# Alternative operand forms for the row gathers in pairs 5 to 12 of the recommendation kernel

A Trainium2 kernel in Tile, reviewed for correctness before it was run.

## The reference

~~~python
import numpy as np
import jax
import jax.numpy as jnp
def _softmax(x, axis=-1):
    return jax.nn.softmax(x, axis=axis)
def _gelu(x):
    return jax.nn.gelu(x, approximate=True)
def _silu(x):
    return jax.nn.silu(x)
def _sigmoid(x):
    return jax.nn.sigmoid(x)
def _layernorm(x, axis=-1, eps=1e-5):
    m = jnp.mean(x, axis=axis, keepdims=True)
    v = jnp.var(x, axis=axis, keepdims=True)
    return (x - m) / jnp.sqrt(v + eps)
def _scatter_add(tgt, idx, src, axis=0):
    return tgt.at[idx].add(src)
def _segment_sum(src, seg, n):
    return jax.ops.segment_sum(src, seg, n)
kernel_name = 'mk_rec_standalone_d1_rec_7086f9'
def setup_inputs(seed: int = 0):
    np.random.seed(seed)
    _w = jnp.asarray
    def _rec_inputs():
        import jax
        import jax.numpy as jnp
        _rk = jax.random.key(seed)
        r_batch_user = jnp.stack([jax.random.randint(jax.random.fold_in(jax.random.fold_in(_rk, 1), 0), (16384,), 18, 99999, jnp.int32), jax.random.randint(jax.random.fold_in(jax.random.fold_in(_rk, 1), 1), (16384,), 0, 99995, jnp.int32), jax.random.randint(jax.random.fold_in(jax.random.fold_in(_rk, 1), 2), (16384,), 0, 99985, jnp.int32), jax.random.randint(jax.random.fold_in(jax.random.fold_in(_rk, 1), 3), (16384,), 4, 99995, jnp.int32), jax.random.randint(jax.random.fold_in(jax.random.fold_in(_rk, 1), 4), (16384,), 6, 99990, jnp.int32), jax.random.randint(jax.random.fold_in(jax.random.fold_in(_rk, 1), 5), (16384,), 6, 100000, jnp.int32), jax.random.randint(jax.random.fold_in(jax.random.fold_in(_rk, 1), 6), (16384,), 12, 99990, jnp.int32), jax.random.randint(jax.random.fold_in(jax.random.fold_in(_rk, 1), 7), (16384,), 2, 99999, jnp.int32), jax.random.randint(jax.random.fold_in(jax.random.fold_in(_rk, 1), 8), (16384,), 1, 99986, jnp.int32), jax.random.randint(jax.random.fold_in(jax.random.fold_in(_rk, 1), 9), (16384,), 14, 99993, jnp.int32), jax.random.randint(jax.random.fold_in(jax.random.fold_in(_rk, 1), 10), (16384,), 13, 99999, jnp.int32), jax.random.randint(jax.random.fold_in(jax.random.fold_in(_rk, 1), 11), (16384,), 5, 99957, jnp.int32), jax.random.randint(jax.random.fold_in(jax.random.fold_in(_rk, 1), 12), (16384,), 1, 100001, jnp.int32), jax.random.randint(jax.random.fold_in(jax.random.fold_in(_rk, 1), 13), (16384,), 12, 99995, jnp.int32), jax.random.randint(jax.random.fold_in(jax.random.fold_in(_rk, 1), 14), (16384,), 13, 100001, jnp.int32), jax.random.randint(jax.random.fold_in(jax.random.fold_in(_rk, 1), 15), (16384,), 30, 99998, jnp.int32), jax.random.randint(jax.random.fold_in(jax.random.fold_in(_rk, 1), 16), (16384,), 18, 100001, jnp.int32), jax.random.randint(jax.random.fold_in(jax.random.fold_in(_rk, 1), 17), (16384,), 12, 100000, jnp.int32), jax.random.randint(jax.random.fold_in(jax.random.fold_in(_rk, 1), 18), (16384,), 1, 99997, jnp.int32), jax.random.randint(jax.random.fold_in(jax.random.fold_in(_rk, 1), 19), (16384,), 8, 100001, jnp.int32), jax.random.randint(jax.random.fold_in(jax.random.fold_in(_rk, 1), 20), (16384,), 12, 100000, jnp.int32), jax.random.randint(jax.random.fold_in(jax.random.fold_in(_rk, 1), 21), (16384,), 37, 99995, jnp.int32), jax.random.randint(jax.random.fold_in(jax.random.fold_in(_rk, 1), 22), (16384,), 7, 99989, jnp.int32), jax.random.randint(jax.random.fold_in(jax.random.fold_in(_rk, 1), 23), (16384,), 0, 100000, jnp.int32), jax.random.randint(jax.random.fold_in(jax.random.fold_in(_rk, 1), 24), (16384,), 9, 99998, jnp.int32), jax.random.randint(jax.random.fold_in(jax.random.fold_in(_rk, 1), 25), (16384,), 6, 99989, jnp.int32), jax.random.randint(jax.random.fold_in(jax.random.fold_in(_rk, 1), 26), (16384,), 5, 99998, jnp.int32), jax.random.randint(jax.random.fold_in(jax.random.fold_in(_rk, 1), 27), (16384,), 5, 99996, jnp.int32), jax.random.randint(jax.random.fold_in(jax.random.fold_in(_rk, 1), 28), (16384,), 6, 99984, jnp.int32), jax.random.randint(jax.random.fold_in(jax.random.fold_in(_rk, 1), 29), (16384,), 19, 99963, jnp.int32), jax.random.randint(jax.random.fold_in(jax.random.fold_in(_rk, 1), 30), (16384,), 3, 99967, jnp.int32), jax.random.randint(jax.random.fold_in(jax.random.fold_in(_rk, 1), 31), (16384,), 44, 99980, jnp.int32), jax.random.randint(jax.random.fold_in(jax.random.fold_in(_rk, 1), 32), (16384,), 6, 99998, jnp.int32), jax.random.randint(jax.random.fold_in(jax.random.fold_in(_rk, 1), 33), (16384,), 29, 99988, jnp.int32), jax.random.randint(jax.random.fold_in(jax.random.fold_in(_rk, 1), 34), (16384,), 52, 99996, jnp.int32), jax.random.randint(jax.random.fold_in(jax.random.fold_in(_rk, 1), 35), (16384,), 27, 100001, jnp.int32), jax.random.randint(jax.random.fold_in(jax.random.fold_in(_rk, 1), 36), (16384,), 0, 99997, jnp.int32), jax.random.randint(jax.random.fold_in(jax.random.fold_in(_rk, 1), 37), (16384,), 7, 99980, jnp.int32), jax.random.randint(jax.random.fold_in(jax.random.fold_in(_rk, 1), 38), (16384,), 9, 99998, jnp.int32), jax.random.randint(jax.random.fold_in(jax.random.fold_in(_rk, 1), 39), (16384,), 21, 99998, jnp.int32), jax.random.randint(jax.random.fold_in(jax.random.fold_in(_rk, 1), 40), (16384,), 0, 99994, jnp.int32), jax.random.randint(jax.random.fold_in(jax.random.fold_in(_rk, 1), 41), (16384,), 3, 99997, jnp.int32), jax.random.randint(jax.random.fold_in(jax.random.fold_in(_rk, 1), 42), (16384,), 8, 99991, jnp.int32), jax.random.randint(jax.random.fold_in(jax.random.fold_in(_rk, 1), 43), (16384,), 19, 99987, jnp.int32), jax.random.randint(jax.random.fold_in(jax.random.fold_in(_rk, 1), 44), (16384,), 20, 99994, jnp.int32), jax.random.randint(jax.random.fold_in(jax.random.fold_in(_rk, 1), 45), (16384,), 22, 99981, jnp.int32), jax.random.randint(jax.random.fold_in(jax.random.fold_in(_rk, 1), 46), (16384,), 12, 99991, jnp.int32), jax.random.randint(jax.random.fold_in(jax.random.fold_in(_rk, 1), 47), (16384,), 4, 99984, jnp.int32), jax.random.randint(jax.random.fold_in(jax.random.fold_in(_rk, 1), 48), (16384,), 20, 99995, jnp.int32), jax.random.randint(jax.random.fold_in(jax.random.fold_in(_rk, 1), 49), (16384,), 22, 100001, jnp.int32), jax.random.randint(jax.random.fold_in(jax.random.fold_in(_rk, 1), 50), (16384,), 2, 99996, jnp.int32), jax.random.randint(jax.random.fold_in(jax.random.fold_in(_rk, 1), 51), (16384,), 14, 99985, jnp.int32), jax.random.randint(jax.random.fold_in(jax.random.fold_in(_rk, 1), 52), (16384,), 4, 99996, jnp.int32), jax.random.randint(jax.random.fold_in(jax.random.fold_in(_rk, 1), 53), (16384,), 9, 99978, jnp.int32), jax.random.randint(jax.random.fold_in(jax.random.fold_in(_rk, 1), 54), (16384,), 7, 99994, jnp.int32), jax.random.randint(jax.random.fold_in(jax.random.fold_in(_rk, 1), 55), (16384,), 20, 99984, jnp.int32), jax.random.randint(jax.random.fold_in(jax.random.fold_in(_rk, 1), 56), (16384,), 23, 99994, jnp.int32), jax.random.randint(jax.random.fold_in(jax.random.fold_in(_rk, 1), 57), (16384,), 6, 99993, jnp.int32), jax.random.randint(jax.random.fold_in(jax.random.fold_in(_rk, 1), 58), (16384,), 22, 99991, jnp.int32), jax.random.randint(jax.random.fold_in(jax.random.fold_in(_rk, 1), 59), (16384,), 3, 99995, jnp.int32), jax.random.randint(jax.random.fold_in(jax.random.fold_in(_rk, 1), 60), (16384,), 9, 99988, jnp.int32), jax.random.randint(jax.random.fold_in(jax.random.fold_in(_rk, 1), 61), (16384,), 4, 99991, jnp.int32), jax.random.randint(jax.random.fold_in(jax.random.fold_in(_rk, 1), 62), (16384,), 13, 99992, jnp.int32), jax.random.randint(jax.random.fold_in(jax.random.fold_in(_rk, 1), 63), (16384,), 17, 99981, jnp.int32), jax.random.randint(jax.random.fold_in(jax.random.fold_in(_rk, 1), 64), (16384,), 5, 99997, jnp.int32), jax.random.randint(jax.random.fold_in(jax.random.fold_in(_rk, 1), 65), (16384,), 12, 99990, jnp.int32), jax.random.randint(jax.random.fold_in(jax.random.fold_in(_rk, 1), 66), (16384,), 46, 99984, jnp.int32), jax.random.randint(jax.random.fold_in(jax.random.fold_in(_rk, 1), 67), (16384,), 9, 99960, jnp.int32), jax.random.randint(jax.random.fold_in(jax.random.fold_in(_rk, 1), 68), (16384,), 26, 99988, jnp.int32)], axis=1)
        r_batch_label = jax.random.randint(jax.random.fold_in(_rk, 2), (16384, 1), 1, 99989, jnp.int32)
        return r_batch_user, r_batch_label
    r_batch_user, r_batch_label = _rec_inputs()
    def _L0_rec_setup():
        import jax, jax.numpy as jnp
        import numpy as np
        ITEM_NUM = 100000
        E = 96
        FG = [20, 20, 10, 10, 2, 2, 2, 1, 1, 1]
        F = sum(FG)
        G = len(FG)
        B = 8192
        EPS_DICE = 1e-09
        EPS_BN = 1e-05
        def _bn_eval(x, eps):
            return x * (1.0 / np.sqrt(1.0 + eps))
        def _dice(x, alpha, eps):
            p = jax.nn.sigmoid(_bn_eval(x, eps))
            return (alpha * (1.0 - p) + p) * x
        def _forward(batch_user, batch_label, emb, W1, b1, a1, W2, b2, W3, b3, Wf1, bf1, af1, Wf2, bf2, af2, Wf3, bf3, window):
            u = emb[batch_user]
            ql = emb[batch_label[:, 0]]
            q = jnp.broadcast_to(ql[:, None, :], u.shape)
            z = jnp.concatenate([q, u, q - u, q * u], axis=-1)
            h = _dice(z @ W1 + b1, a1, EPS_DICE)
            h = h @ W2 + b2
            att = h @ W3 + b3
            eff = (batch_user < ITEM_NUM)[..., None]
            pre = jnp.where(eff, u * att, 0.0)
            pooled = jnp.einsum('gf,bfe->bge', window, pre).reshape(u.shape[0], G * E)
            x = jnp.concatenate([pooled, ql], axis=-1)
            h = _dice(_bn_eval(x @ Wf1 + bf1, EPS_BN), af1, EPS_DICE)
            h = _dice(_bn_eval(h @ Wf2 + bf2, EPS_BN), af2, EPS_DICE)
            return h @ Wf3 + bf3
        key = jax.random.key(seed)
        k = jax.random.split(key, 16)
        def xav(kk, shape):
            return jax.random.normal(kk, shape, jnp.float32) * np.sqrt(2.0 / (shape[0] + shape[1]))
        emb = jax.random.normal(k[0], (ITEM_NUM + 1, E), jnp.float32) * 0.0001
        W1 = xav(k[1], (4 * E, 64))
        b1 = jnp.zeros((64,), jnp.float32)
        a1 = jax.random.uniform(k[2], (64,), jnp.float32)
        W2 = xav(k[3], (64, 16))
        b2 = jnp.zeros((16,), jnp.float32)
        W3 = xav(k[4], (16, 1))
        b3 = jnp.zeros((1,), jnp.float32)
        Wf1 = xav(k[5], ((G + 1) * E, 200))
        bf1 = jnp.zeros((200,), jnp.float32)
        af1 = jax.random.uniform(k[6], (200,), jnp.float32)
        Wf2 = xav(k[7], (200, 80))
        bf2 = jnp.zeros((80,), jnp.float32)
        af2 = jax.random.uniform(k[8], (80,), jnp.float32)
        Wf3 = xav(k[9], (80, 1))
        bf3 = jnp.zeros((1,), jnp.float32)
        wm = np.zeros((G, F), np.float32)
        s = 0
        for i, f in enumerate(FG):
            wm[i, s:s + f] = 1.0
            s += f
        window = jnp.asarray(wm)
        batch_user = jax.random.randint(k[10], (B, F), 0, ITEM_NUM + 1)
        batch_label = jax.random.randint(k[11], (B, 1), 0, ITEM_NUM)
        return dict(batch_user=batch_user, batch_label=batch_label, emb=emb, W1=W1, b1=b1, a1=a1, W2=W2, b2=b2, W3=W3, b3=b3, Wf1=Wf1, bf1=bf1, af1=af1, Wf2=Wf2, bf2=bf2, af2=af2, Wf3=Wf3, bf3=bf3, window=window)
    _L0_rec_all = _L0_rec_setup()
    _L0_rec_in = {k: v for k, v in _L0_rec_all.items() if k in ('emb', 'W1', 'b1', 'a1', 'W2', 'b2', 'W3', 'b3', 'Wf1', 'bf1', 'af1', 'Wf2', 'bf2', 'af2', 'Wf3', 'bf3', 'window', )}
    del _L0_rec_all
    return {
        "r_batch_user": r_batch_user,
        "r_batch_label": r_batch_label,
        "L0_rec_emb": _L0_rec_in["emb"],
        "L0_rec_W1": _L0_rec_in["W1"],
        "L0_rec_b1": _L0_rec_in["b1"],
        "L0_rec_a1": _L0_rec_in["a1"],
        "L0_rec_W2": _L0_rec_in["W2"],
        "L0_rec_b2": _L0_rec_in["b2"],
        "L0_rec_W3": _L0_rec_in["W3"],
        "L0_rec_b3": _L0_rec_in["b3"],
        "L0_rec_Wf1": _L0_rec_in["Wf1"],
        "L0_rec_bf1": _L0_rec_in["bf1"],
        "L0_rec_af1": _L0_rec_in["af1"],
        "L0_rec_Wf2": _L0_rec_in["Wf2"],
        "L0_rec_bf2": _L0_rec_in["bf2"],
        "L0_rec_af2": _L0_rec_in["af2"],
        "L0_rec_Wf3": _L0_rec_in["Wf3"],
        "L0_rec_bf3": _L0_rec_in["bf3"],
        "L0_rec_window": _L0_rec_in["window"],
    }
def reference(r_batch_user, r_batch_label, L0_rec_emb, L0_rec_W1, L0_rec_b1, L0_rec_a1, L0_rec_W2, L0_rec_b2, L0_rec_W3, L0_rec_b3, L0_rec_Wf1, L0_rec_bf1, L0_rec_af1, L0_rec_Wf2, L0_rec_bf2, L0_rec_af2, L0_rec_Wf3, L0_rec_bf3, L0_rec_window):
    import jax
    import jax.numpy as jnp
    def _L0_rec_ref(batch_user, batch_label, emb, W1, b1, a1, W2, b2, W3, b3, Wf1, bf1, af1, Wf2, bf2, af2, Wf3, bf3, window):
        import jax, jax.numpy as jnp
        import numpy as np
        ITEM_NUM = 100000
        E = 96
        FG = [20, 20, 10, 10, 2, 2, 2, 1, 1, 1]
        F = sum(FG)
        G = len(FG)
        B = 8192
        EPS_DICE = 1e-09
        EPS_BN = 1e-05
        def _bn_eval(x, eps):
            return x * (1.0 / np.sqrt(1.0 + eps))
        def _dice(x, alpha, eps):
            p = jax.nn.sigmoid(_bn_eval(x, eps))
            return (alpha * (1.0 - p) + p) * x
        def _forward(batch_user, batch_label, emb, W1, b1, a1, W2, b2, W3, b3, Wf1, bf1, af1, Wf2, bf2, af2, Wf3, bf3, window):
            u = emb[batch_user]
            ql = emb[batch_label[:, 0]]
            q = jnp.broadcast_to(ql[:, None, :], u.shape)
            z = jnp.concatenate([q, u, q - u, q * u], axis=-1)
            h = _dice(z @ W1 + b1, a1, EPS_DICE)
            h = h @ W2 + b2
            att = h @ W3 + b3
            eff = (batch_user < ITEM_NUM)[..., None]
            pre = jnp.where(eff, u * att, 0.0)
            pooled = jnp.einsum('gf,bfe->bge', window, pre).reshape(u.shape[0], G * E)
            x = jnp.concatenate([pooled, ql], axis=-1)
            h = _dice(_bn_eval(x @ Wf1 + bf1, EPS_BN), af1, EPS_DICE)
            h = _dice(_bn_eval(h @ Wf2 + bf2, EPS_BN), af2, EPS_DICE)
            return h @ Wf3 + bf3
        return _forward(batch_user, batch_label, emb, W1, b1, a1, W2, b2, W3, b3, Wf1, bf1, af1, Wf2, bf2, af2, Wf3, bf3, window)
    y = _L0_rec_ref(r_batch_user, r_batch_label, L0_rec_emb, L0_rec_W1, L0_rec_b1, L0_rec_a1, L0_rec_W2, L0_rec_b2, L0_rec_W3, L0_rec_b3, L0_rec_Wf1, L0_rec_bf1, L0_rec_af1, L0_rec_Wf2, L0_rec_bf2, L0_rec_af2, L0_rec_Wf3, L0_rec_bf3, L0_rec_window)
    return y
~~~

## The kernel before

This version passed the check below.

~~~python
from contextlib import ExitStack
import numpy as np
import concourse.bass as bass
import concourse.tile as tile
from concourse import mybir
from concourse._compat import with_exitstack
from concourse.masks import make_identity
F32 = mybir.dt.float32
I32 = mybir.dt.int32
AF = mybir.ActivationFunctionType
ALU = mybir.AluOpType
PSUM = bass.MemoryType.PSUM
P = 128
B, F, E, G = 16384, 69, 96, 10
ITEM_NUM = 100000
H1, H2 = 64, 16
D1, D2 = 200, 80
DH = D1 // 2
BLK = 512
NBLK = B // BLK
FM = 64
NTAIL = F - FM
NS = BLK // FM
NMAIN = BLK // NS
NCH = NMAIN + NTAIL
NQ = BLK // P
NT = NCH * 4
NCOL = NT + NQ
NPAIR = NBLK * NCH // 2
S_DICE = float(1.0 / np.sqrt(1.0 + 1e-9))
S_BN = float(1.0 / np.sqrt(1.0 + 1e-5))
POOL_LAG = 8
NIDS = 4
EARLY = 20
CLOSE = 8
class Pack:
    def __init__(self, **shapes):
        self.places, self.width = {}, 0
        for name, (row, n, m) in shapes.items():
            self.places[name] = slice(row, row + n), slice(self.width, self.width + m)
            self.width += m
    def of(self, tile, name):
        p, c = self.places[name]
        return tile[p, c]
    def fill(self, **values):
        t = np.zeros((P, self.width), np.float32)
        for name, v in values.items():
            p, c = self.places[name]
            t[p, c] = v
        return t
NEAR = Pack(
    W1=(0, E, 4 * H1),
    b1=(E, 1, H1),
    a1=(0, P, 1),
    W2T=(0, H2, 2 * H1),
    W3=(0, H2, 1),
    b2=(0, H2, 1),
    b3=(0, P, 1),
    wtile=(0, P, 2 * G),
)
FAR = Pack(
    wrow=(0, E, NTAIL * G),
    Wf1=(0, E, (G + 1) * D1),
    Wf2=(0, DH, 2 * D2),
    Wf3=(0, D2, 1),
    bf1=(0, DH, 2),
    af1=(0, DH, 2),
    bf2=(0, D2, 1),
    af2=(0, D2, 1),
    bf3=(0, P, 1),
)
@with_exitstack
def rec_kernel(
    ctx: ExitStack,
    tc: tile.TileContext,
    idx0: bass.AP,
    idx: bass.AP,
    emb: bass.AP,
    rows: bass.AP,
    near: bass.AP,
    far: bass.AP,
    out: bass.AP,
):
    nc = tc.nc
    const = ctx.enter_context(tc.tile_pool(name="const", bufs=1))
    ipool = ctx.enter_context(tc.tile_pool(name="ipool", bufs=2))
    upool = ctx.enter_context(tc.tile_pool(name="upool", bufs=14))
    tpool = ctx.enter_context(tc.tile_pool(name="tpool", bufs=4))
    ypool = ctx.enter_context(tc.tile_pool(name="ypool", bufs=6))
    rpool = ctx.enter_context(tc.tile_pool(name="rpool", bufs=2))
    bpool = ctx.enter_context(tc.tile_pool(name="bpool", bufs=2))
    xpool = ctx.enter_context(tc.tile_pool(name="xpool", bufs=1))
    def by_field(ap):
        return ap.rearrange("e (s o) -> e s o", o=1).to_broadcast([ap.shape[0], NS, FM])
    ids = {0: const.tile([P, NCOL], I32, name="ids0")}
    nc.sync.dma_start(out=ids[0], in_=idx0)
    def load_ids(n):
        t = ipool.tile([P, NIDS, NCOL], I32, tag="ids", name=f"ids{n}")
        nc.sync.dma_start(out=t.rearrange("p b n -> p (b n)"), in_=idx[(n - 1) // NIDS])
        for k in range(NIDS):
            ids[n + k] = t[:, k, :]
    wn = const.tile([P, NEAR.width], F32, name="wn")
    nc.sync.dma_start(out=wn, in_=near)
    wf = const.tile([P, FAR.width], F32, name="wf")
    nc.sync.dma_start(out=wf, in_=far)
    ident = const.tile([P, P], F32, name="ident")
    make_identity(nc, ident)
    w1 = NEAR.of(wn, "W1").rearrange("e (k h) -> e k h", h=H1)
    Cq = const.tile([E + 1, H1], F32, name="Cq")
    nc.vector.tensor_add(Cq[0:E, :], w1[:, 0, :], w1[:, 2, :])
    nc.vector.tensor_copy(Cq[E : E + 1], NEAR.of(wn, "b1"))
    Wp = w1[:, 3, :]
    As = [const.tile([P, NMAIN // 4, H1], F32, name=f"A{i}") for i in range(2)]
    nc.vector.tensor_sub(As[0][0:E, 0, :], w1[:, 1, :], w1[:, 2, :])
    nc.vector.tensor_copy(As[0][0:E, 1:, :], As[0][0:E, 0:1, :].to_broadcast([E, NMAIN // 4 - 1, H1]))
    nc.vector.tensor_copy(As[1][0:E], As[0][0:E])
    A = As[0][0:E, 0, :]
    uTs = [[const.tile([P, 512], F32, name=f"uT{v}_{i}") for i in range(3)] for v in range(4)]
    def ones():
        for i in range(3):
            for v in range(4):
                nc.vector.tensor_copy(
                    uTs[v][i][E:P, :].rearrange("e (s f) -> e s f", f=FM),
                    by_field(ident[E:P, E + v * NS : E + (v + 1) * NS]),
                )
    qTs = []
    for i in range(2):
        t = const.tile([E + 1, BLK], F32, name=f"qT{i}")
        nc.vector.memset(t[E : E + 1, :], 1.0)
        qTs.append(t)
    a1c = NEAR.of(wn, "a1")
    na1c = const.tile([P, 1], F32, name="na1c")
    nc.vector.tensor_scalar(na1c, a1c, -1.0, 1.0, ALU.mult, ALU.add)
    w3 = NEAR.of(wn, "W3")
    w3b = const.tile([H2, E], F32, name="w3b")
    nc.vector.tensor_copy(w3b, w3.to_broadcast([H2, E]))
    b2m = const.tile([H2, P], F32, name="b2m")
    nc.vector.tensor_copy(b2m, NEAR.of(wn, "b2").to_broadcast([H2, P]))
    v2 = const.tile([P, 32], F32, name="v2")
    nc.vector.memset(v2, 0.0)
    vrep = const.tile([P, E], F32, name="vrep")
    bb = const.tile([P, 1], F32, name="bb")
    R = NEAR.of(wn, "wtile")
    wr = FAR.of(wf, "wrow").rearrange("e (f g) -> e f g", g=G)
    wf1 = FAR.of(wf, "Wf1").rearrange("e (k n) -> e k n", n=D1)
    wf2 = FAR.of(wf, "Wf2").rearrange("e (k n) -> e k n", n=D2)
    wf3 = FAR.of(wf, "Wf3")
    bf1c = [FAR.of(wf, "bf1")[:, i : i + 1] for i in range(2)]
    af1c = [FAR.of(wf, "af1")[:, i : i + 1] for i in range(2)]
    bf2c = FAR.of(wf, "bf2")
    af2c = FAR.of(wf, "af2")
    bf3c = FAR.of(wf, "bf3")
    res = const.tile([P, NBLK * NQ], F32, name="res")
    def dice_weights(b, a, name):
        sb, sa, sna = (const.tile(list(b.shape), F32, name=f"{name}_{k}") for k in range(3))
        nc.vector.tensor_scalar_mul(sb, b, S_BN * S_DICE)
        nc.vector.tensor_scalar_mul(sa, a, S_BN)
        nc.vector.tensor_scalar(sna, a, -S_BN, S_BN, ALU.mult, ALU.add)
        return sb, sa, sna
    dice1 = [dice_weights(b, a, f"dice1_{i}") for i, (b, a) in enumerate(zip(bf1c, af1c))]
    dice2 = dice_weights(bf2c, af2c, "dice2")
    with tc.tile_pool(name="prep_ps", bufs=1, space=PSUM) as pps:
        pv = pps.tile([P, E], F32, name="pv")
        nc.tensor.matmul(pv, NEAR.of(wn, "W2T"), w3b, start=True, stop=True)
        nc.vector.tensor_copy(vrep, pv)
        for i in range(2):
            nc.vector.tensor_copy(v2[i * H1 : (i + 1) * H1, i : i + 1], pv[i * H1 : (i + 1) * H1, 0:1])
        pb = pps.tile([P, 1], F32, name="pb")
        nc.tensor.matmul(pb, b2m, w3, start=True, stop=True)
        nc.vector.tensor_add(bb, pb, NEAR.of(wn, "b3"))
    ps_tr = ctx.enter_context(tc.tile_pool(name="ps_tr", bufs=2, space=PSUM))
    ps_h = ctx.enter_context(tc.tile_pool(name="ps_h", bufs=2, space=PSUM))
    ps_x = ctx.enter_context(tc.tile_pool(name="ps_x", bufs=2, space=PSUM))
    ps_acc = ctx.enter_context(tc.tile_pool(name="ps_acc", bufs=1, space=PSUM))
    ps_m = ctx.enter_context(tc.tile_pool(name="ps_m", bufs=1, space=PSUM))
    V = const.tile([E, NTAIL, D1], F32, name="V")
    def tail_weights(f):
        nc.vector.tensor_scalar_mul(V[:, f, :], wf1[:, 0, :], wr[:, f, 0:1])
        for g in range(1, G):
            nc.vector.scalar_tensor_tensor(
                V[:, f, :], wf1[:, g, :], wr[:, f, g : g + 1], V[:, f, :], ALU.mult, ALU.add
            )
    def gather(table, dst, index):
        nc.gpsimd.indirect_dma_start(
            out=dst,
            out_offset=None,
            in_=table,
            in_offset=bass.IndirectOffsetOnAxis(ap=index, axis=0),
        )
    def chunk(c):
        n, k = divmod(c, NCH)
        if n == NBLK - 1 and k >= EARLY:
            k = NMAIN + k - EARLY if k < EARLY + NTAIL else k - NTAIL
        return n, k
    def head_gather(n):
        q = bpool.tile([P, NQ, E], F32, tag="q", name=f"q{n}")
        for k in range(NQ):
            gather(emb, q[:, k, :], ids[n][:, NT + k : NT + k + 1])
        return q
    def head_turn(n, q):
        pq = ps_x.tile([E, BLK], F32, tag="x", name=f"pq{n}")
        for k in range(NQ):
            nc.tensor.transpose(pq[:, k * P : (k + 1) * P], q[:, k, :], ident)
        nc.vector.tensor_copy(qTs[n % 2][0:E, 0:BLK], pq)
    def head_rows(n):
        for h in range(2):
            pc = ps_x.tile([P, NMAIN // 8, H1], F32, tag="x", name=f"pc{n}_{h}")
            for k in range(NMAIN // 8):
                x = (h * NMAIN // 8 + k) * 4 * NS
                nc.tensor.matmul(pc[E:P, k, :], qTs[n % 2][:, x : x + 4 * NS], Cq, start=True, stop=True)
            nc.scalar.copy(As[n % 2][E:P, h * NMAIN // 8 : (h + 1) * NMAIN // 8, :], pc[E:P])
    turns = [0] * 4
    def room(k):
        v = k % 4 if k < NMAIN else turns.index(min(turns))
        turns[v] += 1
        return uTs[v][turns[v] % len(uTs[v])]
    def fetch(i, between=None):
        u = upool.tile([P, 8, E], F32, tag="u", name=f"u{i}")
        uT = []
        quT = tpool.tile([E, 2, 512], F32, tag="quT", name=f"quT{i}")
        for j in range(2):
            if j == 1 and between:
                between()
            n, k = chunk(2 * i + j)
            ptr = ps_tr.tile([E, 512], F32, tag="tr", name=f"ptr{i}_{j}")
            for t in range(4):
                gather(rows, u[:, 4 * j + t, :], ids[n][:, 4 * k + t : 4 * k + t + 1])
                nc.tensor.transpose(ptr[:, t * P : (t + 1) * P], u[:, 4 * j + t, :], ident)
            q = qTs[n % 2][0:E]
            if k < NMAIN:
                nc.vector.tensor_tensor(
                    quT[:, j, :].rearrange("e (s f) -> e s f", f=FM),
                    ptr.rearrange("e (s f) -> e s f", f=FM),
                    by_field(q[:, k * NS : (k + 1) * NS]),
                    ALU.mult,
                )
            else:
                nc.vector.tensor_tensor(quT[:, j, :], ptr, q[:, 0:BLK], ALU.mult)
            uT.append(room(k))
            nc.scalar.copy(uT[j][0:E], ptr)
        return u, uT, quT
    def hidden(i, uT, quT):
        ph = ps_h.tile([P, 512], F32, tag="h", name=f"ph{i}")
        places = [chunk(2 * i + j) for j in range(2)]
        sums = [ph[j * H1 : (j + 1) * H1, :] for j in range(2)]
        for (n, k), p in zip(places, sums):
            if k >= NMAIN:
                nc.tensor.matmul(p, Cq, qTs[n % 2], start=True, stop=False)
        for j, ((n, k), p) in enumerate(zip(places, sums)):
            if k < NMAIN:
                nc.tensor.matmul(p, As[n % 2][:, k // 4, :], uT[j], start=True, stop=False)
            else:
                nc.tensor.matmul(p, A, uT[j][0:E], start=False, stop=False)
        for j, p in enumerate(sums):
            nc.tensor.matmul(p, Wp, quT[:, j, :], start=False, stop=True)
        y = ypool.tile([P, 512], F32, tag="y", name=f"y{i}")
        nc.scalar.activation(y, ph, AF.Sigmoid, scale=S_DICE)
        nc.scalar.activation(y, y, AF.Identity, bias=a1c, scale=na1c)
        nc.vector.tensor_mul(y, ph, y)
        return y
    def attend_rows(b, n):
        pr = ps_x.tile([P, 512], F32, tag="x", name=f"prow{b}")[0 : 32 * n]
        for k in range(n):
            nc.tensor.matmul(pr[32 * k : 32 * (k + 1), :], v2, ys[b + k], start=True, stop=True)
        row = rpool.tile([P, 512], F32, tag="row", name=f"row{b}")[0 : 32 * n]
        nc.scalar.copy(row, pr)
        bands[b] = row
    def attend_tail(i, j, y, uT):
        n, k = chunk(2 * i + j)
        pa = ps_x.tile([E, 512], F32, tag="x", name=f"pa{i}_{j}")
        nc.tensor.matmul(pa, vrep[j * H1 : (j + 1) * H1, :], y[j * H1 : (j + 1) * H1, :], start=True, stop=True)
        nc.vector.scalar_tensor_tensor(pres[n][:, k - NMAIN, :], pa, bb[0:E], uT[j][0:E], ALU.add, ALU.mult)
    def spread(b, n):
        row = bands.pop(b)
        pt = ps_x.tile([P, 4, n, 32], F32, tag="x", name=f"patt{b}")
        for t in range(4):
            nc.tensor.transpose(
                pt[:, t].rearrange("p k j -> p (k j)"), row[:, t * P : (t + 1) * P], ident[0 : 32 * n, 0 : 32 * n]
            )
        rw = rpool.tile([P, 16, 2, 2 * G], F32, tag="rw", name=f"rw{b}")[:, 0 : 4 * n]
        for j in range(2):
            nc.vector.scalar_tensor_tensor(
                rw[:, :, j, :],
                pt.rearrange("p t k j -> p (t k) j")[:, :, j : j + 1].to_broadcast([P, 4 * n, 2 * G]),
                bb,
                R.rearrange("p (o g) -> p o g", o=1).to_broadcast([P, 4 * n, 2 * G]),
                ALU.add,
                ALU.mult,
            )
        for k in range(n):
            rws[b + k] = rw[:, k::n]
            ys.pop(b + k)
    def pool(i):
        u, rw = us.pop(i), rws.pop(i)
        todo = [(j, *chunk(2 * i + j)) for j in range(2)]
        todo = [(j, n, k) for j, n, k in todo if k < NMAIN]
        if not todo:
            return
        pa = ps_acc.tile([E, 2, NS, G], F32, tag="acc", name=f"acc{i}")
        for j, n, k in todo:
            for t in range(4):
                nc.tensor.matmul(
                    pa[:, j, 2 * t : 2 * t + 2, :].rearrange("e n g -> e (n g)"),
                    u[:, 4 * j + t, :],
                    rw[:, t, j, :],
                    start=True,
                    stop=True,
                )
        if len(todo) == 2:
            _, n, k = todo[0]
            nc.vector.tensor_copy(
                pooled[n][:, :, k * NS : (k + 2) * NS].rearrange("e g s -> e s g"),
                pa.rearrange("e j s g -> e (j s) g"),
            )
        else:
            j, n, k = todo[0]
            nc.vector.tensor_copy(
                pooled[n][:, :, k * NS : (k + 1) * NS].rearrange("e g s -> e s g"), pa[:, j]
            )
    def dice(x, g, p, b, weights):
        sb, sa, sna = weights
        nc.scalar.activation(g, p, AF.Sigmoid, bias=sb, scale=S_BN * S_DICE)
        nc.scalar.activation(g, g, AF.Identity, bias=sa, scale=sna)
        nc.vector.scalar_tensor_tensor(x, p, b, g, ALU.add, ALU.mult)
    KTOP = G + 1 + NTAIL
    def top1(n, cols, h, part, p1):
        if part == 0:
            banks, tag = (ps_h, "h") if n == NBLK - 1 and cols.start >= BLK // 2 and h == 1 else (ps_m, "m")
            p1 = banks.tile([DH, BLK], F32, tag=tag, name=f"p1_{n}_{h}_{cols.start}")[:, cols]
        for k in range(part * KTOP // 4, (part + 1) * KTOP // 4):
            if k < NTAIL:
                w, x = V[:, k], pres[n][:, k, cols]
            elif k == NTAIL:
                w, x = wf1[:, G], qTs[n % 2][0:E, cols]
            else:
                w, x = wf1[:, k - NTAIL - 1], pooled[n][:, k - NTAIL - 1, cols]
            nc.tensor.matmul(p1, w[:, h * DH : (h + 1) * DH], x, start=(k == 0), stop=(k == KTOP - 1))
        if part < 3:
            return p1
        g1 = xpool.tile([DH, BLK], F32, tag="g1", name=f"g1_{n}_{h}_{cols.start}")[:, cols]
        dice(x1s[n][:, h, cols], g1, p1, bf1c[h], dice1[h])
    def top2(n, cols):
        x2 = xpool.tile([D2, BLK], F32, tag="x2", name=f"x2_{n}_{cols.start}")[:, cols]
        g2 = xpool.tile([DH, BLK], F32, tag="g1", name=f"g2_{n}_{cols.start}")[0:D2, cols]
        p2 = ps_m.tile([D2, BLK], F32, tag="m", name=f"p2_{n}_{cols.start}")[:, cols]
        for i in range(2):
            nc.tensor.matmul(p2, wf2[:, i, :], x1s[n][:, i, cols], start=(i == 0), stop=(i == 1))
        dice(x2, g2, p2, bf2c, dice2)
        return x2
    def top3(n, cols, x2):
        k0, k1 = cols.start // P, cols.stop // P
        p3 = ps_m.tile([P, k1 - k0], F32, tag="m", name=f"p3_{n}_{cols.start}")
        for k in range(k1 - k0):
            nc.tensor.matmul(p3[:, k : k + 1], x2[:, k * P : (k + 1) * P], wf3, start=True, stop=True)
        nc.vector.tensor_scalar(res[:, n * NQ + k0 : n * NQ + k1], p3, bf3c, None, ALU.add)
    def store(n):
        p4 = ps_x.tile([n, P], F32, tag="x", name="p4")
        nc.tensor.transpose(p4, res[:, 0:n], ident)
        r = ypool.tile([P, 512], F32, tag="y", name="r")[0:n, 0:P]
        nc.vector.tensor_copy(r, p4)
        nc.sync.dma_start(out=out[0 : n * P].rearrange("(m p) o -> m (p o)", p=P), in_=r)
    def top3_last(x2):
        p3 = ps_m.tile([1, P], F32, tag="m", name="p3_last")
        nc.tensor.matmul(p3, wf3, x2, start=True, stop=True)
        r = ypool.tile([P, 512], F32, tag="y", name="r1")[0:1, 0:P]
        nc.vector.tensor_scalar(r, p3, bf3c[0:1], None, ALU.add)
        nc.sync.dma_start(out=out[B - P :].rearrange("p o -> o p"), in_=r)
    pooled, pres, x1s, x2s, qs, us, hs, ys, bands, rws, p1s = ({} for _ in range(11))
    def top_steps(n, cols):
        def half(h, part):
            if n not in x1s:
                x1s[n] = xpool.tile([DH, 2, BLK], F32, tag="x1", name=f"x1_{n}")
            p1s[n] = top1(n, cols, h, part, p1s.get(n))
        steps = [lambda h=h, part=part: half(h, part) for h in range(2) for part in range(4)]
        steps.append(lambda: x2s.__setitem__(n, top2(n, cols)))
        if n * BLK + cols.stop < B:
            steps.append(lambda: top3(n, cols, x2s.pop(n)))
        else:
            steps.append(lambda: top3_last(x2s.pop(n)))
        return steps
    def rows_of(b, n):
        return lambda: attend_rows(b, n)
    def spread_of(b, n):
        return lambda: spread(b, n)
    def pool_of(k):
        return lambda: pool(k)
    def hidden_of(k):
        return lambda: ys.__setitem__(k, hidden(k, *hs[k]))
    def tails_of(k):
        def work():
            uT = hs.pop(k)[0]
            for j in range(2):
                if chunk(2 * k + j)[1] >= NMAIN:
                    attend_tail(k, j, ys[k], uT)
        return work
    def fetch_of(k, between=()):
        def work():
            for j in range(2):
                n = chunk(2 * k + j)[0]
                if n not in pooled:
                    pooled[n] = bpool.tile([E, G, BLK], F32, tag="pooled", name=f"pooled{n}")
                    pres[n] = xpool.tile([E, NTAIL, BLK], F32, tag="pre", name=f"pre{n}")
            u, uT, quT = fetch(k, lambda: [w() for w in between])
            us[k], hs[k] = u, (uT, quT)
        return work
    plan = {}
    def at(step, *work):
        plan.setdefault(step, []).extend(work)
    close = NPAIR - CLOSE
    for i in range(close):
        if i >= POOL_LAG:
            at(i, pool_of(i - POOL_LAG))
        if i >= 3 and (i - 3) % 4 == 3:
            at(i, rows_of(i - 6, 4))
        if i >= 3:
            at(i, tails_of(i - 3))
        if i >= 4 and (i - 4) % 4 == 3:
            at(i, spread_of(i - 7, 4))
        if i >= 2:
            at(i, hidden_of(i - 2))
        at(i, fetch_of(i))
    c = close
    at(c, pool_of(c - 8), pool_of(c - 7), tails_of(c - 3), hidden_of(c - 2), fetch_of(c))
    at(c + 1, pool_of(c - 6), pool_of(c - 5), tails_of(c - 2), hidden_of(c - 1), fetch_of(c + 1))
    at(c + 2, rows_of(c - 4, 4), tails_of(c - 1), hidden_of(c), spread_of(c - 4, 4), pool_of(c - 4), fetch_of(c + 2))
    at(c + 3, pool_of(c - 3), pool_of(c - 2), hidden_of(c + 1), fetch_of(c + 3, [hidden_of(c + 2)]))
    at(c + 4, pool_of(c - 1), fetch_of(c + 4, [hidden_of(c + 3)]))
    at(c + 5, rows_of(c, 4), spread_of(c, 4), pool_of(c), fetch_of(c + 5, [hidden_of(c + 4)]))
    at(c + 6, pool_of(c + 1), pool_of(c + 2), fetch_of(c + 6, [hidden_of(c + 5)]))
    at(c + 7, pool_of(c + 3), rows_of(c + 4, 2), fetch_of(c + 7, [spread_of(c + 4, 2), hidden_of(c + 6)]))
    for n in range(NBLK):
        first, end = n * NCH // 2, ((n + 1) * NCH - 1) // 2
        if n > 0:
            if n % NIDS == 1:
                at(first - 20, lambda n=n: load_ids(n))
            at(first - 14, lambda n=n: qs.__setitem__(n, head_gather(n)))
            at(first - 11, lambda n=n: head_turn(n, qs.pop(n)))
            at(first - 9, lambda n=n: head_rows(n))
        if n < NBLK - 2:
            for s, work in enumerate(top_steps(n, slice(0, BLK))):
                at(end + POOL_LAG + 4 + s, work)
        elif n == NBLK - 2:
            for s, work in enumerate(top_steps(n, slice(0, BLK))):
                at(end + POOL_LAG + s // 2, work)
    for f in range(NTAIL):
        at(2 + 2 * f, lambda f=f: tail_weights(f))
    quarter = [top_steps(NBLK - 1, slice(r * P, (r + 1) * P)) for r in range(NQ)]
    for s in range(10):
        at(c - 4 + s // 3, quarter[0][s])
        at(c + s // 3, quarter[1][s])
    d = NPAIR
    at(d, pool_of(c + 4), hidden_of(c + 7), pool_of(c + 5), *quarter[2][0:4], rows_of(c + 6, 2), quarter[2][4])
    at(d, spread_of(c + 6, 2), *quarter[2][5:8], pool_of(c + 6), quarter[2][8], pool_of(c + 7))
    at(d, quarter[2][9], quarter[3][0], lambda: store(B // P - 1), *quarter[3][1:])
    with tc.manual_schedule():
        qs[0] = head_gather(0)
        head_turn(0, qs.pop(0))
        head_rows(0)
        ones()
        for i in range(NPAIR + 1):
            for work in plan.pop(i, []):
                work()
    assert not plan
def kernel(**inputs):
    import concourse.bacc as bacc
    from concourse.bass_utils import run_bass_kernel_spmd
    x = {k.removeprefix("L0_rec_").removeprefix("r_"): np.asarray(v) for k, v in inputs.items()}
    user = x["batch_user"].reshape(NBLK, BLK, F)
    main = user[:, :, :FM].reshape(NBLK, NMAIN * 4, P).transpose(0, 2, 1)
    tail = user[:, :, FM:].reshape(NBLK, NQ, P, NTAIL).transpose(0, 2, 3, 1).reshape(NBLK, P, NTAIL * NQ)
    labels = x["batch_label"].reshape(NBLK, NQ, P).transpose(0, 2, 1)
    window = x["window"]
    wtile = np.zeros((2, FM, 2, G), np.float32)
    for n in range(2):
        wtile[n, :, n, :] = window[:, :FM].T
    ids = np.concatenate([main, tail, labels], axis=2)
    groups = np.concatenate([ids[1:], ids[:1]], axis=0).reshape(-1, NIDS, P, NCOL)
    def side_by_side(a, n):
        return a.reshape(n, -1, a.shape[1]).transpose(1, 0, 2).reshape(-1, n * a.shape[1])
    arrays = {
        "idx0": ids[0],
        "idx": groups.transpose(0, 2, 1, 3).reshape(-1, P, NIDS * NCOL),
        "emb": x["emb"],
        "rows": np.concatenate([x["emb"][:ITEM_NUM], np.zeros((1, E), np.float32)], axis=0),
        "near": NEAR.fill(
            W1=side_by_side(x["W1"], 4),
            b1=x["b1"],
            a1=np.tile(x["a1"], 2)[:, None],
            W2T=np.tile(x["W2"].T, 2),
            W3=x["W3"],
            b2=x["b2"][:, None],
            b3=x["b3"],
            wtile=wtile.reshape(P, 2 * G),
        ),
        "far": FAR.fill(
            wrow=window[:, FM:].T.reshape(-1),
            Wf1=side_by_side(x["Wf1"], G + 1),
            Wf2=side_by_side(x["Wf2"], 2),
            Wf3=x["Wf3"],
            bf1=x["bf1"].reshape(2, DH).T,
            af1=x["af1"].reshape(2, DH).T,
            bf2=x["bf2"][:, None],
            af2=x["af2"][:, None],
            bf3=x["bf3"],
        ),
    }
    arrays = {f"in_{k}": np.ascontiguousarray(v) for k, v in arrays.items()}
    nc = bacc.Bacc("TRN2", target_bir_lowering=False, num_devices=1)
    args = [
        nc.dram_tensor(k, v.shape, mybir.dt.from_np(v.dtype), kind="ExternalInput").ap() for k, v in arrays.items()
    ]
    out = nc.dram_tensor("out_0", (B, 1), F32, kind="ExternalOutput").ap()
    with tile.TileContext(nc) as tc:
        rec_kernel(tc, *args, out)
    r = run_bass_kernel_spmd(nc, [arrays], core_ids=[0])
    return r.results[0]["out_0"]
~~~

## The change

The change issues some of the user-row gathers of pairs 5 to 12 in other, equivalent forms, so that the forms can be compared inside one working kernel. The forms are rows and destination viewed as bf16, as uint8 or as int32, a gather with a non-fatal bounds check, and a gather whose indices come from a contiguous [P, 1] tile of their own. Every form moves the same 384 bytes per row to the same place, so the result stays as it was. All other pairs keep the plain fp32 gather.

~~~diff
--- before.py
+++ after.py
@@ -6,8 +6,10 @@
 from concourse._compat import with_exitstack
 from concourse.masks import make_identity
 F32 = mybir.dt.float32
 I32 = mybir.dt.int32
+BF16 = mybir.dt.bfloat16
+U8 = mybir.dt.uint8
 AF = mybir.ActivationFunctionType
 ALU = mybir.AluOpType
 PSUM = bass.MemoryType.PSUM
 P = 128
@@ -29,8 +31,9 @@
 NPAIR = NBLK * NCH // 2
 S_DICE = float(1.0 / np.sqrt(1.0 + 1e-9))
 S_BN = float(1.0 / np.sqrt(1.0 + 1e-5))
 POOL_LAG = 8
+FORMS = range(5, 13)
 NIDS = 4
 EARLY = 20
 CLOSE = 8
 class Pack:
@@ -179,15 +182,35 @@
         for g in range(1, G):
             nc.vector.scalar_tensor_tensor(
                 V[:, f, :], wf1[:, g, :], wr[:, f, g : g + 1], V[:, f, :], ALU.mult, ALU.add
             )
-    def gather(table, dst, index):
+    def gather(table, dst, index, **bounds):
         nc.gpsimd.indirect_dma_start(
             out=dst,
             out_offset=None,
             in_=table,
             in_offset=bass.IndirectOffsetOnAxis(ap=index, axis=0),
+            **bounds,
         )
+    own = {}
+    def own_ids():
+        for i in FORMS:
+            own[i] = const.tile([P, 1], I32, name=f"own{i}")
+            nc.vector.tensor_copy(own[i], ids[0][:, 8 * i + 4 : 8 * i + 5])
+    def gather_form(i, g, dst, index):
+        form = g if i in FORMS else 0
+        if form == 1:
+            gather(rows.bitcast(BF16), dst.bitcast(BF16), index)
+        elif form == 2:
+            gather(rows.bitcast(U8), dst.bitcast(U8), index)
+        elif form == 3:
+            gather(rows, dst, index, bounds_check=ITEM_NUM, oob_is_err=False)
+        elif form == 4:
+            gather(rows, dst, own[i])
+        elif form == 5:
+            gather(rows.bitcast(I32), dst.bitcast(I32), index)
+        else:
+            gather(rows, dst, index)
     def chunk(c):
         n, k = divmod(c, NCH)
         if n == NBLK - 1 and k >= EARLY:
             k = NMAIN + k - EARLY if k < EARLY + NTAIL else k - NTAIL
@@ -223,9 +246,9 @@
                 between()
             n, k = chunk(2 * i + j)
             ptr = ps_tr.tile([E, 512], F32, tag="tr", name=f"ptr{i}_{j}")
             for t in range(4):
-                gather(rows, u[:, 4 * j + t, :], ids[n][:, 4 * k + t : 4 * k + t + 1])
+                gather_form(i, 4 * j + t, u[:, 4 * j + t, :], ids[n][:, 4 * k + t : 4 * k + t + 1])
                 nc.tensor.transpose(ptr[:, t * P : (t + 1) * P], u[:, 4 * j + t, :], ident)
             q = qTs[n % 2][0:E]
             if k < NMAIN:
                 nc.vector.tensor_tensor(
@@ -456,8 +479,9 @@
         qs[0] = head_gather(0)
         head_turn(0, qs.pop(0))
         head_rows(0)
         ones()
+        own_ids()
         for i in range(NPAIR + 1):
             for work in plan.pop(i, []):
                 work()
     assert not plan
~~~

## The check

The check is the build for the chip, then a run in the instruction-level simulator with its race detector on. The run must end, and the outputs must be finite and agree with the reference within bounds. The ways it can end:

A. it passes
B. a data race: two accesses to the same memory (SBUF, PSUM or DRAM) that nothing orders, a PSUM bank conflict among them
C. a semaphore race: a wait that different increments can meet, or an increment or clear that is not ordered with a wait and can change what the wait sees
D. deadlock or hang: instructions wait on each other for ever, whether the build finds the cycle, the simulator stops, or the run times out
E. NaN or inf turns up in an output or on the way
F. wrong values: finite, but they differ from the reference by more than the check allows
G. a read of memory that was never written or still holds another tile's data, or an access out of bounds
H. the build refuses the kernel: no space, an operand or instruction that the hardware rules do not allow, or a check of the builder such as low-precision accumulation
I. the chip stops the program with an error

## The review, before the run

**Which gathers change.** `form = g if i in FORMS else 0` has g = 4j + t, from 0 to 7. Forms 1, 2 and 3 fall on j = 0, and forms 4 and 5 on j = 1. Values 0, 6 and 7 reach the plain `else`. That makes 8 gathers per special form and 40 in all.

**Indices of form 4.** For i = 5..12 the chunk numbers are 10..25. NCH is 69, so n = 0 and k = 2i + j. At g = 4 the old index column is `4 * k + t` = 4(2i + 1) = 8i + 4. `own_ids` copies `ids[0][:, 8 * i + 4 : 8 * i + 5]`, the same column. VectorE computes in fp32, but ids stay at or below 100000, far under 2^24 (the Trainium skill, "VectorE: DVE Perf Modes"), so the int32 copy is exact.

**Order around `own`.** The sync DMA fills `ids[0]`, VectorE copies it, and the Pool gather reads `own[i]`. Tile sees all three accesses on its own tiles. `own_ids()` is emitted before the plan loop, and each `own` tile is written once and never recycled. No wait cycle arises: the copy needs only the ids load.

**Space.** Adding up the pools gives about 208,900 bytes per partition before the change: const 56.6 K, upool 43.0 K, bpool 44.0 K, xpool 18.4 K, and the rest. Usable SBUF is about 212,992 bytes. Eight [P, 1] tiles add 256 bytes at 32-byte padding, or 1 KiB at 128. Either fits. PSUM is untouched.

**The `u` slots.** upool has 14 slots, so pairs 5 to 12 are the first users of theirs, with no earlier tile in flight. Each transpose reads exactly the 96 words its gather wrote. If dependency tracking goes by tile and bytes, the bitcast views are ordered like the plain ones. The first write of each `u` is the plain gather at g = 0.

**Shapes and strides.** [100001, 96] fp32 becomes 192 bf16 or 384 uint8 elements per row, and the destination slice is contiguous and widens equally. Row pitch stays 384 bytes if the index multiplier follows the bitcast view. Both sides share a dtype, so nothing is cast. A builder that refuses a size-changing `bitcast`, or 1-byte indirect rows, would stop the build; nothing in the code settles that.

**Bounds check.** `bounds_check=ITEM_NUM` is 100000, the last row of a 100001-row table, which is right for an inclusive bound. With an exclusive bound, id 100000 would be skipped and leave unwritten memory. Form 3 covers 1024 ids, of which 96 lie in the six main fields that can reach 100000. The chance of one is about 0.1 percent, so either meaning is harmless in practice.

**Least trusted place: `gather(rows.bitcast(BF16), dst.bitcast(BF16), index)`.** The low half of an fp32 word is arbitrary mantissa bits. Read as bf16, one in 256 has an all-ones exponent, which is inf or NaN. Form 1 moves 8 × 128 × 96 = 98,304 words, so about 384 such patterns pass. If the simulator tests DMA elements in the access pattern's dtype, it stops here. If the gather copies bytes, as a same-dtype DMA should, the transposes see finite fp32 again. The uint8 and int32 views carry no such risk.

**Numerics.** Embeddings are about 1e-4, so attended rows are far smaller than the `ql` term in the top layer. Even a disturbed low half-word would not move the output past a bound.

**Schedule.** The manual plan, the pool lag, matmul groups and store DMAs keep their order. The only new work is eight tiny copies plus the waits Tile generates.

Chances: A 0.53, B 0.03, C 0.01, D 0.02, E 0.23, F 0.02, G 0.04, H 0.11, I 0.01.

Forecast: A

## The result

The version produced NaN or inf.

~~~text
NonfiniteError: in_rows has 50 nan elements, 0.20345052083333334% of the runs that the gather moves
~~~

## The repair

A later version passed the same check. Against the failing version:

~~~diff
--- before.py
+++ after.py
@@ -7,7 +7,7 @@
 from concourse.masks import make_identity
 F32 = mybir.dt.float32
 I32 = mybir.dt.int32
-BF16 = mybir.dt.bfloat16
+I16 = mybir.dt.int16
 U8 = mybir.dt.uint8
 AF = mybir.ActivationFunctionType
 ALU = mybir.AluOpType
@@ -199,7 +199,7 @@
     def gather_form(i, g, dst, index):
         form = g if i in FORMS else 0
         if form == 1:
-            gather(rows.bitcast(BF16), dst.bitcast(BF16), index)
+            gather(rows.bitcast(I16), dst.bitcast(I16), index)
         elif form == 2:
             gather(rows.bitcast(U8), dst.bitcast(U8), index)
         elif form == 3:
~~~

## Why

**The fault.** `gather(rows.bitcast(BF16), dst.bitcast(BF16), index)` declares fp32 data to be bf16. The bytes are right, but the declared type is not. Each 4-byte word of `rows` becomes two bf16 elements. The upper one holds the sign, exponent and leading mantissa bits, and is a finite bf16 near the true value. The lower one holds the last 16 mantissa bits of the fp32 number. Those bits are arbitrary, because the table is `jax.random.normal(...) * 0.0001`.

Read as bf16, the lower half has an 8-bit exponent field. All ones in that field means inf or NaN, and arbitrary bits give that one time in 256. Of those patterns, one in 128 has a zero mantissa and is inf; the others are NaN.

**The arithmetic of the message.** One gather moves 128 rows, one per partition. Each row is 96 words, or 192 bf16 elements, so a gather moves 128 × 192 = 24,576 elements. The message gives 50 elements as 0.20345052083333334%, and 50 / 24,576 is exactly that fraction. The message therefore counts one form-1 gather.

Half of the elements, 12,288, are low halves. The expected NaN count is 12,288 / 256 × 127/128, about 47.6. The observed 50 is well within chance. The number fits low mantissa halves read as bf16, and no corruption of the table is needed to explain it.

**Order of events.** The message names `in_rows`, the DRAM input, so the values were rejected on the source side of the gather. No transpose or matmul needed to run on them. By code order the first form-1 gather is i = 5, g = 1 (j = 0, t = 1), since `FORMS` starts at 5 and `form = g`. The message does not name the instruction. The other seven form-1 gathers should each hold about as many such patterns, so removing only one pair from `FORMS` would not have helped.

**The repair.** The line that matters is `gather(rows.bitcast(I16), dst.bitcast(I16), index)`. It keeps the 2-byte element, the 192 elements per row and the bytes that land in `u`. An integer has no NaN or inf pattern, so the check finds nothing to reject. `I16 = mybir.dt.int16` replaces the definition of `BF16`, which only this form used.

Nothing about the movement of data is changed. In that sense the edit satisfies the check rather than curing wrong arithmetic. It is still the proper form, because raw halves of fp32 words are not bf16 numbers and the integer view does not claim that they are.

The uint8 form, the int32 form, the bounds check and `own[i]` are the same in the failing and the passing version, so they have no part in the fault. The pass also shows that the build accepts these size-changing views and the 1-byte rows.

**Not settled.** The pass does not show whether `bounds_check` is inclusive, since very probably no id in form 3 reaches 100000. Nothing shows whether infs were counted apart from the 50 NaNs.

## On a chip

Probably only the checker objects. The skill page "DMA: Bandwidth & Descriptors" gives memcpy as the default DMA operation and speaks of a cast where source and destination dtypes differ or the destination is float32r; here both sides are bf16, so the same bytes should land and the fp32 transposes should read finite values. No run on a chip is shown.

## The review in hindsight

The review named the cause and the line, and chose another letter. Its "Least trusted place" quoted the bf16 gather, gave the one-in-256 rate and counted about 384 patterns over eight gathers, which is 48 per gather against the 50 NaNs reported. It then put 0.23 on E and forecast A.

What went wrong is the weighing. The review wrote "If the simulator tests DMA elements in the access pattern's dtype, it stops here", which is what happened. Beside it stood "If the gather copies bytes, as a same-dtype DMA should, the transposes see finite fp32 again." That is sound about the data that lands, but it does not rule out the first: a byte copy can still have its operands tested by dtype. The review left the question open and gave the second the greater weight.

The code had already settled one half: `rows` is random fp32 data, the view is a float type, so non-finite elements in the declared operand were practically certain in every form-1 gather. Only the simulator's behaviour was open, and nothing in the code decides that. With that half certain, and with a listed case for NaN or inf "on the way", E deserved more weight than 0.23.

The other closed suspicions held: the int32 index copy, the fit in SBUF, and the ordering of the views all stand, since the repaired version passes with the same tiles and same-sized views.

## What to carry to other kernels

When a copy or gather views its data through another dtype, ask what each element means in that dtype, and not only whether the bytes arrive. Where the low mantissa bits are arbitrary, halves of fp32 words read as bf16 are inf or NaN about once in 256 low halves, so a tile of a few thousand such words is almost sure to contain some. For a raw-byte view in a DMA whose two sides share a dtype, prefer an integer dtype: the int16 view of the same gather passed where the bf16 view was rejected. For a copy on a compute engine, check first that the integer form is exact.
